# Recurrent layers, expert-choice MoE, attention and token-choice MoE

A Trainium2 kernel in Tile, and a series of changes to it. Each change is traced through the code, then its result is given.

The kernel runs three recurrent layers, an expert-choice MoE layer, an attention layer and a token-choice MoE layer over 4096 tokens that stay in SBUF in `x_ext`. In the last layer four groups of eight token chunks are routed, and GpSimd scatters each token row into `rows` in DRAM: expert `e` owns 4224 rows starting at `e * LT`, and 128 rows of `none` follow the end of its list. Vector operations then build `tab`, from which `load` takes a row base, a weight row and a reload flag for each of 143 tiles. Each tile of 128 rows is transposed, passed through its expert's weights and added by an accumulating scatter into `acc[t % 2]`. The token scatters are declared free of order among themselves in group `lists`, and a memset of `full`, made dependent on all of them, is declared the fence of that group.

## The inputs

The reference program's inputs, by name, type and shape:

~~~text
L0_attn_x: float32 [8, 512, 256]
L0_attn_conv_w: float32 [3, 256, 4]
L0_attn_conv_b: float32 [3, 256]
L0_attn_wr_w: float32 [3, 256, 256]
L0_attn_wr_b: float32 [3, 256]
L0_attn_wi_w: float32 [3, 256, 256]
L0_attn_wi_b: float32 [3, 256]
L0_attn_log_a: float32 [3, 256]
L0_attn_wo_w: float32 [3, 256, 256]
L0_attn_norm_w: float32 [3, 256]
L0_attn_norm_out_w: float32 [256]
L0_ffn_Wg: float32 [256, 8]
L0_ffn_W1: float32 [8, 256, 512]
L0_ffn_W2: float32 [8, 512, 256]
L1_attn_Wq: float32 [256, 256]
L1_attn_Wk: float32 [256, 256]
L1_attn_Wv: float32 [256, 256]
L1_attn_rel_table: float32 [511, 16]
L1_attn_gamma: float32 [256]
L1_attn_beta: float32 [256]
L1_ffn_router_w: float32 [256, 16]
L1_ffn_router_b: float32 [16]
L1_ffn_w1: float32 [16, 256, 512]
L1_ffn_b1: float32 [16, 512]
L1_ffn_w2: float32 [16, 512, 256]
L1_ffn_b2: float32 [16, 256]
~~~

## The kernel

This version passes the check below. Parts that the changes do not touch are left out, as marked.

~~~python
import math
from contextlib import ExitStack
import numpy as np
import concourse.bass as bass
import concourse.tile as tile
from concourse import mybir
from concourse.masks import make_identity
F32 = mybir.dt.float32
I32 = mybir.dt.int32
AF = mybir.ActivationFunctionType
ALU = mybir.AluOpType
AX = mybir.AxisListType
PSUM = bass.MemoryType.PSUM
P = 128
B, S, D = 8, 512, 256
T = B * S
NC = T // P
DC = D // P
NL, KCONV = 3, 4
F = 512
FC = F // P
E0, E1, TOPK = 8, 16, 4
CAP = T // E0
H, HD, HP = 16, 16, 32
LN_EPS, RMS_EPS, ATT_EPS = 1e-5, 1e-6, 1e-3
LOG_LO, CUM_LO = math.log(1e-7), -80.0
CB, WRB, WIB, LA, NRM, NPAR = 4, 5, 6, 7, 8, 9
RW = D + E1 + 4
NT1 = (T * TOPK + E1 * (P - 1)) // P
LT = T + P
NW = 3
WPK = DC * F + FC * D + FC + 4
def layernorm(nc, pool, dst, src, n, eps, name):
    st = pool.tile([P, n, 6], F32, tag=f"ln_st{n}", name=f"st_{name}")
    mv = pool.tile([P, n, 2], F32, tag=f"ln_mv{n}", name=f"mv_{name}")
    rs = pool.tile([P, n], F32, tag=f"ln_rs{n}", name=f"rs_{name}")
# ... lines 37 to 47 left out
def transpose_tokens(nc, psum, tag, ident, xT, x_tok, group):
    for dc in range(DC):
        ps = psum.tile([P, 4 * P], F32, tag=tag, name=f"tp_{group}_{dc}")
# ... lines 51 to 61 left out
def recurrent_layers(tc, x_tok, xT, ident, eps6, eps5, a):
    nc = tc.nc
    NB = 2
    W = NB * S
    NCH = W // P
    with ExitStack() as ctx:
        wp = ctx.enter_context(tc.tile_pool(name="rw", bufs=1))
        big = ctx.enter_context(tc.tile_pool(name="rbig", bufs=2))
        sm = ctx.enter_context(tc.tile_pool(name="rsm", bufs=2))
        psA = ctx.enter_context(tc.tile_pool(name="rpsA", bufs=2, space=PSUM))
        psB = ctx.enter_context(tc.tile_pool(name="rpsB", bufs=2, space=PSUM))
        psT = ctx.enter_context(tc.tile_pool(name="rpsT", bufs=2, space=PSUM))
        par = wp.tile([P, NL, DC, NPAR], F32, name="par")
# ... lines 75 to 81 left out
        for n in ("wr", "wi", "wo"):
            w[n] = wp.tile([P, NL, DC, D], F32, name=n)
# ... lines 84 to 87 left out
        nwb = wp.tile([P, D], F32, name="nwb")
        nc.scalar.dma_start(nwb, a["nw_last"].partition_broadcast(P))
        nob = wp.tile([P, D], F32, name="nob")
# ... lines 91 to 96 left out
        ones = wp.tile([P, 1], F32, name="ones")
        nc.vector.memset(ones, 1.0)
        hb = wp.tile([P, NL, DC, 2], F32, name="hb")
        nc.vector.tensor_scalar_mul(hb, par[:, :, :, WRB : WIB + 1], 0.5)
        la = par[:, :, :, LA]
        sp = wp.tile([P, NL, DC], F32, name="sp")
        lin = wp.tile([P, NL, DC], F32, name="lin")
# ... lines 104 to 110 left out
        neg4 = wp.tile([P, NL, DC], F32, name="neg4")
        pos4 = wp.tile([P, NL, DC], F32, name="pos4")
        neg8 = wp.tile([P, NL, DC], F32, name="neg8")
        mlim = wp.tile([P, NL, DC], F32, name="mlim")
        clim = wp.tile([P, NL, DC], F32, name="clim")
# ... lines 116 to 121 left out
        for l in range(NL):
            for q in range(T // W):
                tg = f"{l}_{q}"
                xc = big.tile([P, DC, W], F32, tag="xc", name=f"xc_{tg}")
# ... lines 126 to 137 left out
                R = big.tile([P, DC, W], F32, tag="R", name=f"R_{tg}")
                I = big.tile([P, DC, W], F32, tag="I", name=f"I_{tg}")
                for g, (wn, dst) in enumerate((("wr", R), ("wi", I))):
                    for oc in range(DC):
                        ps = psA.tile([P, W], F32, tag="gate", name=f"gate_{tg}_{g}_{oc}")
# ... lines 143 to 154 left out
                Q = big.tile([P, DC, W], F32, tag="Q", name=f"Q_{tg}")
                C = big.tile([P, DC, W], F32, tag="C", name=f"C_{tg}")
                En = big.tile([P, DC, W], F32, tag="E", name=f"E_{tg}")
# ... lines 158 to 190 left out
                Y = big.tile([P, NCH, D], F32, tag="Y", name=f"Y_{tg}")
                ss = sm.tile([P, NCH], F32, tag="ss", name=f"ss_{tg}")
                for c in range(0, NCH, 2):
                    ps = psB.tile([P, 2, D], F32, tag="wo", name=f"wo_{tg}_{c}")
# ... lines 195 to 204 left out
                    for j in range(2):
                        junk = sm.tile([P, D], F32, tag="junk", name=f"junk_{tg}_{c}_{j}")
# ... lines 207 to 211 left out
                if l < NL - 1:
                    for c in range(NCH):
                        nc.vector.tensor_scalar_mul(Y[:, c, :], Y[:, c, :], ss[:, c : c + 1])
                    for dc in range(DC):
                        for g in range(NCH // 4):
                            ps = psT.tile([P, 512], F32, tag="tp", name=f"tp_{tg}_{dc}_{g}")
# ... lines 218 to 228 left out
                ss2 = sm.tile([P, NCH], F32, tag="ss2", name=f"ss2_{tg}")
                for c in range(NCH):
# ... lines 231 to 233 left out
                    junk = sm.tile([P, D], F32, tag="junk", name=f"junk2_{tg}_{c}")
# ... lines 235 to 243 left out
                xs = x_tok[:, q * NCH : (q + 1) * NCH, :]
                nc.gpsimd.tensor_add(xs, xs, Y)
                layernorm(nc, sm, xs, xs, NCH, eps5, tg)
def experts(tc, ctx, pools, x_tok, xT, w1, w2, n, gate, bias=None):
    nc = tc.nc
    wp, hp, psH, psO = pools
    TB = 512
    for e in range(n):
        w1s = wp.tile([P, DC, F], F32, tag="w1", name=f"w1_{e}")
        nc.sync.dma_start(w1s, w1[e].rearrange("(dc p) f -> p dc f", p=P))
        w2s = wp.tile([P, FC, D], F32, tag="w2", name=f"w2_{e}")
        nc.sync.dma_start(w2s, w2[e].rearrange("(fc p) d -> p fc d", p=P))
        for t in range(T // TB):
            hT = hp.tile([P, FC, TB], F32, tag="hT", name=f"hT_{e}_{t}")
            for fc in range(FC):
                ps = psH.tile([P, TB], F32, tag="h", name=f"h_{e}_{t}_{fc}")
                for dc in range(DC):
# ... lines 261 to 266 left out
                    )
                if bias is None:
                    nc.scalar.activation(hT[:, fc, :], ps, AF.Gelu)
                else:
# ... lines 271 to 273 left out
            for c2 in range(TB // P // 2):
                po = psO.tile([P, 2, D], F32, tag="o", name=f"o_{e}_{t}_{c2}")
# ... lines 276 to 285 left out
                for j in range(2):
                    c = t * (TB // P) + 2 * c2 + j
                    nc.vector.scalar_tensor_tensor(
                        x_tok[:, c, :], po[:, j, :], gate(e, c), x_tok[:, c, :],
                        ALU.mult, ALU.add,
                    )
def expert_choice_gates(nc, rp, psR, ident, x_tok_T, a, G):
    NS = NC // 2
    wg = rp.tile([P, DC, E0], F32, name="wg")
    nc.sync.dma_start(wg, a["Wg"].rearrange("(dc p) e -> p dc e", p=P))
    blk = rp.tile([P, P], F32, name="blk")
    nc.sync.dma_start(blk, a["c_blk"])
    low = rp.tile([P, P], F32, name="low")
    nc.sync.dma_start(low, a["c_low"])
    lg = psR.tile([P, NC, E0], F32, tag="r", name="lg0")
# ... lines 301 to 306 left out
    ex = rp.tile([P, NC, E0], F32, name="ex0")
    st = rp.tile([P, NC], F32, name="st0")
    nc.vector.reduce_max(st, lg, AX.X)
    nc.vector.tensor_sub(ex, lg, st.unsqueeze(2).to_broadcast([P, NC, E0]))
    nc.scalar.activation(ex, ex, AF.Exp)
    nc.vector.reduce_sum(st, ex, AX.X)
    nc.vector.reciprocal(st, st)
    pr = rp.tile([P, 2, E0, NS], F32, name="pr0")
# ... lines 315 to 320 left out
    pt_ps = psR.tile([P, 2 * P], F32, tag="r", name="pt_ps")
# ... lines 322 to 325 left out
    pt = rp.tile([P, 2 * P], F32, name="pt")
    nc.vector.tensor_copy(pt, pt_ps)
    thr = rp.tile([P, 1], I32, name="thr")
    nc.vector.memset(thr, 0)
    for bit in range(29, -1, -1):
        cand = rp.tile([P, 1], I32, tag="cand", bufs=2, name=f"cand{bit}")
        nc.vector.tensor_single_scalar(cand, thr, 1 << bit, ALU.bitwise_or)
        hit = rp.tile([P, 2 * P], F32, tag="hit", bufs=2, name=f"hit{bit}")
        cnt = rp.tile([P, 1], F32, tag="cnt", bufs=2, name=f"cnt{bit}")
        nc.vector.tensor_scalar(
            hit, pt, cand.bitcast(F32), None, ALU.is_ge, ALU.add, accum_out=cnt
        )
        tot = psR.tile([P, 1], F32, tag="r", name=f"tot{bit}")
        nc.tensor.matmul(tot, blk, cnt, start=True, stop=True)
        ge = rp.tile([P, 1], I32, tag="ge", bufs=2, name=f"ge{bit}")
        nc.vector.tensor_single_scalar(ge, tot, float(CAP), ALU.is_ge)
        nc.vector.scalar_tensor_tensor(
            thr, ge, bit, thr, ALU.logical_shift_left, ALU.bitwise_or
        )
    thr_f = thr.bitcast(F32)
    sel = rp.tile([P, 2 * P], F32, name="sel")
    eq = rp.tile([P, 2 * P], F32, name="eq")
    rank = rp.tile([P, 2 * P], F32, name="rank")
    ngt = rp.tile([P, 1], F32, name="ngt")
    left = rp.tile([P, 1], F32, name="left")
    one = rp.tile([P, 1], F32, name="one")
    nc.vector.memset(one, 1.0)
    nc.vector.tensor_scalar(sel, pt, thr_f, None, ALU.is_gt, ALU.add, accum_out=ngt)
    nc.vector.tensor_scalar(eq, pt, thr_f, None, ALU.is_equal)
    nc.vector.tensor_tensor_scan(
        rank, one.to_broadcast([P, 2 * P]), eq, 0.0, ALU.mult, ALU.add
    )
    before = psR.tile([P, 1], F32, tag="r", name="before")
    nc.tensor.matmul(before, blk, ngt, start=True, stop=False)
    nc.tensor.matmul(before, low, rank[:, 2 * P - 1 : 2 * P], start=False, stop=True)
    nc.vector.tensor_scalar(left, before, -1.0, float(CAP), ALU.mult, ALU.add)
    nc.vector.scalar_tensor_tensor(eq, rank, left, eq, ALU.is_le, ALU.mult)
    nc.vector.tensor_add(sel, sel, eq)
    sl_ps = psR.tile([P, 2 * P], F32, tag="r", name="sl_ps")
# ... lines 365 to 368 left out
    sl = rp.tile([P, 2, E0, NS], F32, name="sl")
    nc.vector.tensor_copy(sl.rearrange("p j e s -> p (j e s)"), sl_ps)
    desc = rp.tile([P, E0, NS], F32, name="desc")
    for e in range(E0):
        nc.vector.memset(desc[:, e, :], float(E0 - e))
    for jh in range(2):
        Sj, Pj, Gj = sl[:, jh], pr[:, jh], G[:, jh]
        def across(op, src, dst):
            nc.vector.tensor_reduce(dst, src.rearrange("p e s -> p s e"), AX.X, op)
        def spread(v):
            return v.unsqueeze(1).to_broadcast([P, E0, NS])
        top = rp.tile([P, NS], F32, tag="top", bufs=2, name=f"top{jh}")
        wgt = rp.tile([P, NS], F32, tag="wgt", bufs=2, name=f"wgt{jh}")
        across(ALU.max, Sj, top)
        nc.vector.tensor_sub(Sj, spread(top), Sj)
        nc.vector.scalar_tensor_tensor(Pj, Sj, -4.0, Pj, ALU.mult, ALU.add)
        across(ALU.max, Pj, wgt)
        nc.vector.tensor_tensor(Sj, Pj, spread(wgt), ALU.is_equal)
        nc.vector.tensor_mul(Sj, Sj, desc)
        across(ALU.max, Sj, top)
        nc.vector.tensor_tensor(Sj, Sj, spread(top), ALU.is_equal)
        nc.vector.tensor_mul(Gj, Sj, spread(wgt))
def expert_choice_layer(tc, x_tok, xT, ident, eps5, a):
    nc = tc.nc
    with ExitStack() as ctx:
        rp = ctx.enter_context(tc.tile_pool(name="m0r", bufs=1))
        wp = ctx.enter_context(tc.tile_pool(name="m0w", bufs=2))
        hp = ctx.enter_context(tc.tile_pool(name="m0h", bufs=3))
        sm = ctx.enter_context(tc.tile_pool(name="m0s", bufs=2))
        psR = ctx.enter_context(tc.tile_pool(name="m0psR", bufs=2, space=PSUM))
        psH = ctx.enter_context(tc.tile_pool(name="m0psH", bufs=3, space=PSUM))
        psO = ctx.enter_context(tc.tile_pool(name="m0psO", bufs=3, space=PSUM))
        for g in range(NC // 4):
            transpose_tokens(nc, psH, "h", ident, xT, x_tok, g)
        G = rp.tile([P, 2, E0, NC // 2], F32, name="G0")
        expert_choice_gates(nc, rp, psR, ident, xT, a, G)
        def gate(e, c):
            return G[:, c % 2, e, c // 2 : c // 2 + 1]
        experts(tc, ctx, (wp, hp, psH, psO), x_tok, xT, a["W1"], a["W2"], E0, gate)
# ... lines 408 to 410 left out
def attention_layer(tc, x_tok, xT, ident, eps5, eps3, a):
    nc = tc.nc
    NQ = S // P
    VW = HD + 1
    with ExitStack() as ctx:
        wp = ctx.enter_context(tc.tile_pool(name="aw", bufs=1))
        qk = ctx.enter_context(tc.tile_pool(name="aqk", bufs=2))
        pp = ctx.enter_context(tc.tile_pool(name="ap", bufs=10))
        sm = ctx.enter_context(tc.tile_pool(name="as", bufs=2))
        wq = wp.tile([P, DC, H * HP], F32, name="wq")
        nc.sync.dma_start(wq, a["Wq"].rearrange("(dc p) o -> p dc o", p=P))
        wk = wp.tile([P, DC, H * HP], F32, name="wk")
        nc.sync.dma_start(wk, a["Wk"].rearrange("(dc p) o -> p dc o", p=P))
        wv = wp.tile([P, DC, D], F32, name="wv")
        nc.sync.dma_start(wv, a["Wv"].rearrange("(dc p) o -> p dc o", p=P))
        bt = wp.tile([P, 8, P], F32, name="bt")
        nc.sync.dma_start(bt, a["bt"].rearrange("p (i y) -> p i y", i=8))
        gam = wp.tile([P, D], F32, name="gam")
        nc.sync.dma_start(gam, a["gamma"].partition_broadcast(P))
        bet = wp.tile([P, D], F32, name="bet")
        nc.sync.dma_start(bet, a["beta"].partition_broadcast(P))
        krow = wp.tile([P, 1], F32, name="krow")
        nc.sync.dma_start(krow, a["c_krow"])
        V = wp.tile([P, NC, H, VW], F32, name="V")
        AO = wp.tile([P, NC, D], F32, name="AO")
        nc.gpsimd.memset(V[:, :, :, HD : HD + 1], 1.0)
        with ExitStack() as pre:
            psT = pre.enter_context(tc.tile_pool(name="apsT", bufs=3, space=PSUM))
            psV = pre.enter_context(tc.tile_pool(name="apsV", bufs=3, space=PSUM))
            for g in range(NC // 4):
                transpose_tokens(nc, psT, "t", ident, xT, x_tok, g)
                for c in range(4 * g, 4 * g + 4, 2):
                    ps = psV.tile([P, 2, D], F32, tag="o", name=f"v_{c}")
# ... lines 444 to 452 left out
            for h in range(H):
                bh = sm.tile([P, 7, 8, HD], F32, tag="bh", name=f"bh_{h}")
                y0 = 4 * (15 - h)
                for wdw in range(7):
                    nc.gpsimd.tensor_copy(bh[:, wdw], bt[:, :, y0 + wdw : y0 + wdw + 61 : 4])
                bhf = bh.rearrange("p w i j -> p w (i j)")
                ps = psV.tile([P, NQ, B, HD], F32, tag="o", name=f"bv_{h}")
# ... lines 460 to 473 left out
        psA = ctx.enter_context(tc.tile_pool(name="apsA", bufs=3, space=PSUM))
        psB = ctx.enter_context(tc.tile_pool(name="apsB", bufs=3, space=PSUM))
        psO = ctx.enter_context(tc.tile_pool(name="apsO", bufs=1, space=PSUM))
        psM = ctx.enter_context(tc.tile_pool(name="apsM", bufs=1, space=PSUM))
        po = psO.tile([P, S], F32, name="po")
        nc.vector.memset(po, 0.0)
        nmx = [wp.tile([P, NQ, 4, HP], F32, name=f"nmx{i}") for i in range(2)]
        for t in nmx:
            nc.gpsimd.memset(t, 0.0)
        units = [(b, g) for b in range(B) for g in range(H // 4)]
        qTs, kTs, qAs, pes = {}, {}, {}, {}
        def proj(u, n):
            b, g = units[u]
            wt = (wq, wk)[n]
            ps = psM.tile([P, S], F32, tag="m", name=f"qk_{u}_{n}")
# ... lines 489 to 493 left out
            if n == 0:
                qTs[u] = qk.tile([P, S], F32, tag="qT", name=f"qT_{u}")
                nc.scalar.mul(qTs[u], ps, D ** -0.5)
            else:
                kTs[u] = qk.tile([P, S], F32, tag="kT", bufs=3, name=f"kT_{u}")
                nc.scalar.activation(kTs[u], ps, AF.Identity, bias=krow)
        def scores(u, i):
            qc, pair = i // 2, i % 2
            for h4 in (2 * pair, 2 * pair + 1):
                r = slice(h4 * HP, (h4 + 1) * HP)
                ps = psA.tile([P, S], F32, tag="s", name=f"s_{u}_{i}_{h4}")
                nc.tensor.matmul(
                    ps, qTs[u][r, qc * P : (qc + 1) * P], kTs[u][r, :], start=True, stop=True
                )
                nc.vector.tensor_reduce(
                    nmx[u % 2][:, qc, h4, HD : HD + 1], ps, AX.X, ALU.max, negate=True
                )
        def maxima(u):
            ps = psM.tile([P, S], F32, tag="m", name=f"mx_{u}")
            for qc in range(NQ):
                nc.tensor.transpose(
                    ps[:, qc * P : (qc + 1) * P],
                    nmx[u % 2][:, qc].rearrange("p h r -> p (h r)"), ident,
                )
            qAs[u] = qk.tile([P, S], F32, tag="qA", name=f"qA_{u}")
            nc.vector.tensor_add(qAs[u], qTs[u], ps)
        def expo(u, i):
            kc, pair = i // 2, 1 - i % 2
            for h4 in (2 * pair, 2 * pair + 1):
                r = slice(h4 * HP, (h4 + 1) * HP)
                ps = psB.tile([P, S], F32, tag="t", name=f"t_{u}_{i}_{h4}")
                nc.tensor.matmul(
                    ps, kTs[u][r, kc * P : (kc + 1) * P], qAs[u][r, :], start=True, stop=True
                )
                pes[u, kc, h4] = pp.tile([P, S], F32, tag="pe", name=f"pe_{u}_{kc}_{h4}")
                nc.scalar.activation(pes[u, kc, h4], ps, AF.Exp)
        def weigh(u, kc):
            b, g = units[u]
            for h4 in range(4):
                nc.tensor.matmul(
                    po[h4 * HP : h4 * HP + VW, :], V[:, b * NQ + kc, 4 * g + h4, :],
                    pes.pop((u, kc, h4)), start=(kc == 0), stop=(kc == NQ - 1),
                )
        def finish(u):
            b, g = units[u]
            oT = qk.tile([P, S], F32, tag="oT", name=f"oT_{u}")
            nc.scalar.copy(oT, po)
            ps = psM.tile([P, NQ, 4, HP], F32, tag="m", name=f"ot_{u}")
# ... lines 542 to 545 left out
            den = sm.tile([P, NQ * 4], F32, tag="den", name=f"den_{u}")
            psf = ps.rearrange("p q h r -> p (q h) r")
            nc.vector.reciprocal(den, psf[:, :, HD])
            on = sm.tile([P, NQ, 4, HD], F32, tag="on", name=f"on_{u}")
# ... lines 550 to 553 left out
            dst = AO[:, b * NQ : (b + 1) * NQ, g * 4 * HD : (g + 1) * 4 * HD]
            nc.gpsimd.tensor_add(dst, dst, on.rearrange("p q h d -> p q (h d)"))
        U = len(units)
        proj(0, 0)
# ... lines 558 to 575 left out
        for g in range(NC // 8):
# ... lines 577 to 579 left out
            nc.vector.tensor_mul(ao, ao, gam.unsqueeze(1).to_broadcast([P, 8, D]))
            nc.gpsimd.tensor_add(xs, xs, bet.unsqueeze(1).to_broadcast([P, 8, D]))
            nc.vector.tensor_add(xs, xs, ao)
            layernorm(nc, sm, xs, xs, 8, eps5, f"ax_{g}")
def token_choice_layer(tc, x_ext, xT, ident, eps5, a, out):
    nc = tc.nc
    G = 8
    x_tok = x_ext[:, :, :D]
    with ExitStack() as ctx:
        rp = ctx.enter_context(tc.tile_pool(name="m1r", bufs=1))
        gp = ctx.enter_context(tc.tile_pool(name="m1g", bufs=2))
        hp = ctx.enter_context(tc.tile_pool(name="m1h", bufs=3))
        sm = ctx.enter_context(tc.tile_pool(name="m1s", bufs=2))
        psX = ctx.enter_context(tc.tile_pool(name="m1psX", bufs=2, space=PSUM))
        psH = ctx.enter_context(tc.tile_pool(name="m1psH", bufs=3, space=PSUM))
        psO = ctx.enter_context(tc.tile_pool(name="m1psO", bufs=3, space=PSUM))
        dram = ctx.enter_context(tc.tile_pool(name="m1d", bufs=1, space=bass.MemoryType.DRAM))
        rows = dram.tile([E1 * LT + P, RW], F32, name="rows1")
        acc = [dram.tile([T + P, D], F32, name=f"acc{i}") for i in range(2)]
        wr = rp.tile([P, DC, E1], F32, name="wr1")
        nc.sync.dma_start(wr, a["router_w"].rearrange("(dc p) e -> p dc e", p=P))
        rb = rp.tile([P, E1], F32, name="rb1")
        nc.sync.dma_start(rb, a["router_b"].partition_broadcast(P))
        b2 = rp.tile([E1, D], F32, name="b2")
        nc.sync.dma_start(b2, a["b2"])
        tri = rp.tile([P, P], F32, name="tri")
        nc.sync.dma_start(tri, a["c_tri"])
        iot = rp.tile([P, E1], F32, name="iot")
        nc.sync.dma_start(iot, a["c_iota"].partition_broadcast(P))
        off = rp.tile([P, E1], F32, name="off")
        nc.vector.tensor_scalar_mul(off, iot, float(LT))
        ones = rp.tile([P, P], F32, name="ones1")
        nc.vector.memset(ones, 1.0)
        zero = rp.tile([P, D], F32, name="zero1")
# ... lines 614 to 616 left out
        nc.sync.dma_start(acc[0][T : T + P, :], zero)
        nc.gpsimd.memset(x_ext[:, :, D + E1 :], 0.0)
        ids = x_ext[:, :, D + E1 : D + E1 + 1].bitcast(I32)
        nc.gpsimd.iota(ids, pattern=[[P, NC], [0, 1]], base=0, channel_multiplier=1)
        none = rp.tile([P, RW], F32, name="none")
        nc.gpsimd.memset(none, 0.0)
        nc.gpsimd.iota(
            none[:, D + E1 : D + E1 + 1].bitcast(I32), pattern=[[0, 1]], base=T, channel_multiplier=1
        )
        nc.sync.dma_start(rows[E1 * LT :, :], none)
        run = rp.tile([P, G + 1, E1], F32, name="run")
        nc.vector.memset(run[:, 0, :], 0.0)
        def to_list(place, row):
            ins = nc.gpsimd.indirect_dma_start(
                out=rows[:, :], out_offset=bass.IndirectOffsetOnAxis(ap=place, axis=0),
                in_=row, in_offset=None, bounds_check=E1 * LT - 1, oob_is_err=False,
            )
            tc.declare_no_dep(ins.ins, group="lists", reason="rows of their own")
            tc.add_to_no_dep_group("lists", ins.ins)
            scat.append(ins.ins)
        scat = []
        for g in range(NC // G):
            cs = slice(g * G, (g + 1) * G)
            for h in range(G // 4):
                transpose_tokens(nc, psH, "h", ident, xT, x_tok, g * G // 4 + h)
            lg = psX.tile([P, G, E1], F32, tag="x", name=f"lg1_{g}")
# ... lines 643 to 649 left out
            pr = gp.tile([P, G, E1], F32, tag="pr", name=f"pr1_{g}")
            st = gp.tile([P, G], F32, tag="st", name=f"st1_{g}")
            def spread(v):
                return v.unsqueeze(2).to_broadcast([P, G, E1])
            nc.vector.tensor_add(pr, lg, rb.unsqueeze(1).to_broadcast([P, G, E1]))
            nc.vector.reduce_max(st, pr, AX.X)
            nc.vector.tensor_sub(pr, pr, spread(st))
            nc.scalar.activation(pr, pr, AF.Exp)
            nc.vector.reduce_sum(st, pr, AX.X)
            nc.vector.reciprocal(st, st)
            nc.vector.tensor_mul(pr, pr, spread(st))
            m8 = gp.tile([P, G, 8], F32, tag="m8", name=f"m8_{g}")
            i8 = gp.tile([P, G, 8], mybir.dt.uint32, tag="i8", name=f"i8_{g}")
# ... lines 663 to 665 left out
            fi = gp.tile([P, G, TOPK], F32, tag="fi", name=f"fi_{g}")
            nc.vector.tensor_copy(fi, i8[:, :, :TOPK])
            hot = gp.tile([P, G * TOPK, E1], F32, tag="hot", name=f"hot_{g}")
            nc.vector.tensor_tensor(
                hot, iot.unsqueeze(1).to_broadcast([P, G * TOPK, E1]),
                fi.rearrange("p g k -> p (g k)").unsqueeze(2).to_broadcast([P, G * TOPK, E1]),
                ALU.is_equal,
            )
            M = gp.tile([P, G, E1], F32, tag="M", name=f"M_{g}")
            nc.vector.tensor_reduce(
                M, hot.rearrange("p (g k) e -> p g e k", k=TOPK), AX.X, ALU.add
            )
            C = x_ext[:, cs, D : D + E1]
            nc.vector.tensor_mul(pr, pr, M)
            nc.vector.reduce_sum(st, m8[:, :, :TOPK], AX.X)
            nc.vector.reciprocal(st, st)
            nc.vector.tensor_mul(C, pr, spread(st))
            for j in range(G):
                nc.vector.tensor_add(run[:, j + 1, :], run[:, j, :], M[:, j, :])
            rk = psX.tile([P, G, E1], F32, tag="x", name=f"rk_{g}")
            nc.tensor.matmul(rk, tri, M, start=True, stop=False)
            nc.tensor.matmul(rk, ones, run[:, :G, :], start=False, stop=True)
            nc.vector.tensor_add(pr, rk, off.unsqueeze(1).to_broadcast([P, G, E1]))
            nc.vector.tensor_copy(run[:, 0, :], run[:, G, :])
            nc.vector.tensor_mul(
                hot.rearrange("p (g k) e -> p g k e", k=TOPK),
                hot.rearrange("p (g k) e -> p g k e", k=TOPK),
                pr.unsqueeze(2).to_broadcast([P, G, TOPK, E1]),
            )
            nc.vector.reduce_sum(fi.rearrange("p g k -> p (g k)"), hot, AX.X)
            slot = rp.tile([P, G, TOPK], I32, name=f"slot_{g}")
            nc.vector.tensor_copy(slot, fi)
            for j in range(G):
                for k in range(TOPK):
                    to_list(slot[:, j, k : k + 1], x_ext[:, g * G + j, :])
            for h in range(G // 4):
                ps = psX.tile([E1, 4 * P], F32, tag="x", name=f"ct_ps{g}_{h}")
                for j in range(4):
                    nc.tensor.transpose(ps[:, j * P : (j + 1) * P], C[:, 4 * h + j, :], ident)
                ct = gp.tile([E1, 4 * P], F32, tag="ct", name=f"ct_{g}_{h}")
                nc.vector.tensor_copy(ct, ps)
                xb = gp.tile([P, 4, D], F32, tag="xb", name=f"xb_{g}_{h}")
                for c2 in range(2):
                    po = psO.tile([P, 2, D], F32, tag="o", name=f"b2_{g}_{h}_{c2}")
# ... lines 710 to 718 left out
        nps = psX.tile([P, E1], F32, tag="x", name="n_ps")
        nc.tensor.matmul(nps, ones, run[:, 0, :], start=True, stop=True)
        n = rp.tile([P, E1], F32, name="n1")
        nc.vector.tensor_copy(n, nps)
        nb_i = rp.tile([P, E1], I32, name="nb_i")
        nc.vector.tensor_scalar_add(nb_i, n, float(P - 1))
        nc.vector.tensor_single_scalar(nb_i, nb_i, 7, ALU.logical_shift_right)
        nb = rp.tile([P, E1], F32, name="nb")
        nc.vector.tensor_copy(nb, nb_i)
        cum = rp.tile([P, E1], F32, name="cum")
        nc.vector.tensor_tensor_scan(cum, ones[:, :E1], nb, 0.0, ALU.mult, ALU.add)
        tno = rp.tile([P, NT1], F32, name="tno")
        nc.sync.dma_start(tno, a["c_tile"].partition_broadcast(P))
        pno = rp.tile([P, 1], F32, name="pno")
        nc.sync.dma_start(pno, a["c_part"])
        def by_t(v):
            return v.unsqueeze(1).to_broadcast([P, NT1, E1])
        def by_e(v):
            return v.unsqueeze(2).to_broadcast([P, NT1, E1])
        end = rp.tile([P, E1], I32, name="end1")
        nc.vector.scalar_tensor_tensor(end, n, pno, off, ALU.add, ALU.add)
        for e in range(E1):
            to_list(end[:, e : e + 1], none)
        full = rp.tile([P, 1], F32, name="full")
        fence = nc.gpsimd.memset(full, 0.0).ins
        for ins in scat:
            tc.add_manual_dep(fence, ins.name, mybir.DependencyInfo(
                mybir.DependencyClass.Sync, mybir.DependencyReason.DATA), reason="lists")
        tc.declare_fence(fence, group="lists")
        big = rp.tile([P, NT1, E1], F32, name="big1")
        et = rp.tile([P, NT1], F32, name="et")
        blk = rp.tile([P, NT1], F32, name="blk1")
        nc.vector.tensor_tensor(big, by_t(cum), by_e(tno), ALU.is_le)
        nc.vector.reduce_sum(et, big, AX.X)
        nc.vector.tensor_mul(big, big, by_t(nb))
        nc.vector.reduce_sum(blk, big, AX.X)
        nc.vector.tensor_sub(blk, tno, blk)
        tab = rp.tile([P, NT1, 4], I32, name="tab")
        nc.vector.memset(tab, 1)
        nc.vector.tensor_scalar_mul(blk, blk, float(P))
        nc.vector.scalar_tensor_tensor(blk, et, float(LT), blk, ALU.mult, ALU.add)
        nc.vector.tensor_scalar_min(tab[:, :, 0], blk, float(E1 * LT))
        nc.vector.tensor_scalar(tab[:, :, 1], et, float(P), float(E1 * P - P), ALU.mult, ALU.min)
        nc.vector.tensor_tensor(
            tab[:, NW:, 2], et[:, NW:], et[:, : NT1 - NW], ALU.not_equal
        )
        ws = [rp.tile([P, WPK], F32, name=f"ws{i}") for i in range(NW)]
        xgs, regs, hTs = {}, {}, {}
        def load(t):
            base, wrow, new = (
                nc.values_load_multi_w_load_instructions(
                    tab[0:1, t, n : n + 1], engines=[mybir.EngineType.SP], min_val=0, max_val=hi,
                    skip_runtime_bounds_check_because="clamped where the table is made",
                )[1][0]
                for n, hi in enumerate((E1 * LT, E1 * P - P, 1))
            )
            xg = hp.tile([P, RW], F32, tag="xg", bufs=4, name=f"xg_{t}")
            nc.sync.dma_start(xg, rows[bass.ds(base, P), :])
            nc.sync.dma_start(
                ws[t % NW], a["w_pack"].rearrange("e p f -> (e p) f")[bass.ds(wrow, P), :],
                cond=new,
            )
            xgs[t] = xg
        def turn(t):
            xg = xgs[t]
            ps = psX.tile([P, DC, P], F32, tag="x", name=f"xp_{t}")
            for dc in range(DC):
                nc.tensor.transpose(ps[:, dc, :], xg[:, dc * P : (dc + 1) * P], ident)
            xq = hp.tile([P, DC, P], F32, tag="xq", name=f"xq_{t}")
            nc.vector.tensor_copy(xq, ps)
            xgs[t] = (xg, xq)
        def first(t):
            xg, xq = xgs[t]
            w = ws[t % NW]
            ps = psH.tile([P, FC, P], F32, tag="h", name=f"h_{t}")
            hT = hp.tile([P, FC, P], F32, tag="hT", name=f"hT_{t}")
# ... lines 795 to 804 left out
        def second(t):
# ... lines 806 to 808 left out
            ps = psO.tile([P, D], F32, tag="o", name=f"o_{t}")
# ... lines 810 to 814 left out
            gt = sm.tile([P, 1], F32, tag="gt", bufs=4, name=f"gt_{t}")
            junk = sm.tile([P, E1], F32, tag="junk", name=f"junk_{t}")
            nc.vector.scalar_tensor_tensor(
                junk, iot, et[:, t : t + 1], xg[:, D : D + E1], ALU.is_equal, ALU.mult,
                accum_out=gt,
            )
            y = hp.tile([P, D], F32, tag="y", bufs=4, name=f"y_{t}")
            nc.vector.tensor_scalar_mul(y, ps, gt)
            nc.gpsimd.indirect_dma_start(
                out=acc[t % 2][:, :],
                out_offset=bass.IndirectOffsetOnAxis(ap=xg[:, D + E1 : D + E1 + 1].bitcast(I32), axis=0),
                in_=y, in_offset=None, compute_op=ALU.add,
            )
        for t in range(3):
            load(t)
        turn(0)
        for t in range(NT1 + 1):
            if t < NT1:
                first(t)
            if t + 1 < NT1:
                turn(t + 1)
            if t > 0:
                second(t - 1)
                if t + 2 < NT1:
                    load(t + 2)
        for g in range(NC // 4):
            ys = []
            for i in range(2):
                yt = hp.tile([P, 4, D], F32, tag=f"f{i}", name=f"f{i}_{g}")
                nc.sync.dma_start(
                    yt, acc[i][g * 4 * P : (g + 1) * 4 * P, :].rearrange("(c p) d -> p c d", p=P)
                )
                ys.append(yt)
            nc.gpsimd.tensor_add(ys[0], ys[0], ys[1])
            layernorm(nc, sm, ys[0], ys[0], 4, eps5, f"m1_{g}")
            nc.sync.dma_start(
                out[g * 4 * P : (g + 1) * 4 * P, :].rearrange("(c p) d -> p c d", p=P), ys[0]
            )
def block(tc, a, out, stages=4):
    nc = tc.nc
    with tc.tile_pool(name="const", bufs=1) as cp:
        ident = cp.tile([P, P], F32, name="ident")
        make_identity(nc, ident)
        eps = {}
        for n, v in (("eps5", LN_EPS), ("eps6", RMS_EPS), ("eps3", ATT_EPS)):
            eps[n] = cp.tile([P, 1], F32, name=n)
            nc.vector.memset(eps[n], v)
        x_ext = cp.tile([P, NC, RW], F32, name="x_ext")
        x_tok = x_ext[:, :, :D]
        xT = cp.tile([P, DC, T], F32, name="xT")
        recurrent_layers(tc, x_tok, xT, ident, eps["eps6"], eps["eps5"], a)
# ... lines 866 to 869 left out
        if stages > 3:
            token_choice_layer(tc, x_ext, xT, ident, eps["eps5"], a, out)
        else:
            nc.sync.dma_start(out.rearrange("(c p) d -> p c d", p=P), x_tok)
def layouts(i):
    con = np.ascontiguousarray
    i = {k: np.asarray(v) for k, v in i.items()}
# ... lines 877 to 880 left out
    m["par"] = con(np.concatenate(
        [chan(i["L0_attn_" + n]) for n in ("conv_w", "conv_b", "wr_b", "wi_b", "log_a", "norm_w")],
        axis=3,
    ))
    for n in ("wr", "wi", "wo"):
# ... lines 886 to 892 left out
    m["Wv"], m["gamma"], m["beta"] = i["L1_attn_Wv"], i["L1_attn_gamma"], i["L1_attn_beta"]
    tab = i["L1_attn_rel_table"]
    row = 8 * np.arange(P)[None, None, :] + 7 + np.arange(8)[:, None, None] - np.arange(8)[None, :, None]
    m["bt"] = con(tab[np.minimum(row, tab.shape[0] - 1)].transpose(0, 3, 1, 2).reshape(P, 8 * P))
    m["router_w"], m["router_b"] = i["L1_ffn_router_w"], i["L1_ffn_router_b"]
    m["w_pack"] = con(np.concatenate([
# ... lines 899 to 901 left out
        np.zeros((E1, P, 4), i["L1_ffn_b1"].dtype),
    ], axis=2))
    m["b2"] = i["L1_ffn_b2"]
    p = np.arange(P)
    same = (p[:, None] // 16) == (p[None, :] // 16)
    m["c_tri"] = (p[:, None] < p[None, :]).astype(np.float32)
    m["c_iota"] = np.arange(E1, dtype=np.float32)
    m["c_tile"] = np.arange(NT1, dtype=np.float32)
    m["c_part"] = p.astype(np.float32).reshape(P, 1)
    m["c_krow"] = (p % HP == HD).astype(np.float32).reshape(P, 1)
    m["c_blk"] = same.astype(np.float32)
    m["c_low"] = (same & (p[:, None] < p[None, :])).astype(np.float32)
    return m
def kernel(**inputs):
    import concourse.bacc as bacc
    from concourse.bass_utils import run_bass_kernel_spmd
    nc = bacc.Bacc("TRN2", target_bir_lowering=False, num_devices=1)
    arrays, aps = {}, {}
    for name, v in layouts(inputs).items():
        arrays[f"in_{name}"] = np.ascontiguousarray(v)
        aps[name] = nc.dram_tensor(
            f"in_{name}", v.shape, mybir.dt.from_np(v.dtype), kind="ExternalInput"
        ).ap()
    out = nc.dram_tensor("out", (T, D), F32, kind="ExternalOutput").ap()
    with tile.TileContext(nc) as tc:
# ... lines 927 to 930 left out
~~~

## The check

Each version is built for the chip and then run in the instruction-level simulator with its race detector on. The run must end, and the outputs must be finite and agree with the reference within bounds. A version can fail by a data race (a PSUM bank conflict among them), a semaphore race, a deadlock, NaN or inf, wrong values, a read of memory that it has not written, or a refusal by the build. The simulator fills memory that was never written with NaN and refuses most reads of bytes that still belong to an earlier tile. Tile gives a tile its slot at its first write; tiles of one tag take their slots in the order in which the code first writes them, while other ready work may be reordered; a deadlock over slots is found when the kernel is built.

## Change 1, to the kernel above

~~~diff
--- before.py
+++ after.py
@@ -735,16 +735,6 @@
             return v.unsqueeze(1).to_broadcast([P, NT1, E1])
         def by_e(v):
             return v.unsqueeze(2).to_broadcast([P, NT1, E1])
-        end = rp.tile([P, E1], I32, name="end1")
-        nc.vector.scalar_tensor_tensor(end, n, pno, off, ALU.add, ALU.add)
-        for e in range(E1):
-            to_list(end[:, e : e + 1], none)
-        full = rp.tile([P, 1], F32, name="full")
-        fence = nc.gpsimd.memset(full, 0.0).ins
-        for ins in scat:
-            tc.add_manual_dep(fence, ins.name, mybir.DependencyInfo(
-                mybir.DependencyClass.Sync, mybir.DependencyReason.DATA), reason="lists")
-        tc.declare_fence(fence, group="lists")
         big = rp.tile([P, NT1, E1], F32, name="big1")
         et = rp.tile([P, NT1], F32, name="et")
         blk = rp.tile([P, NT1], F32, name="blk1")
~~~

The change removes the 16 scatters of `none` to the rows at `end`, together with the memset of `full`, its manual dependencies on `scat` and its fence on group `lists`. Two things are to be checked: whether every row of `rows` that `load` fetches has been written, and whether each such fetch waits for the scatters made by `to_list`.

Two kinds of writers of `rows` remain: 4 * 32 = 128 token scatters and the store of `none` at `rows[E1 * LT :, :]`. List `e` therefore fills exactly n rows from `e * 4224`. `nb_i` adds 127 and shifts right by 7, which rounds n up to whole blocks, and `load` always fetches `rows[bass.ds(base, P), :]`, 128 rows. In the last block of a list whose n is not a multiple of 128, only n mod 128 rows have a writer. The removed scatters at `end` were what covered rows n to n + 127.

The fetches in `load` come after all scatters in the code, and the removed memset of `full` was the fence that stood for group `lists`. Their order cannot rescue the tail: with all 128 scatters finished, no instruction has written those rows.

The first list whose n is not a multiple of 128 thus makes `load` read NaN out of `rows`. On a chip the stale bytes would serve as gates and as row numbers into `acc`, so the harm is real there too.

Verdict: it produces NaN or inf.

Result: the version produced NaN or inf.

~~~text
NonfiniteError: rows1_11128 has 25668 nan elements, 72.65625%
~~~

## Change 2, to the kernel above

~~~diff
--- before.py
+++ after.py
@@ -756,9 +756,8 @@
         tab = rp.tile([P, NT1, 4], I32, name="tab")
         nc.vector.memset(tab, 1)
         nc.vector.tensor_scalar_mul(blk, blk, float(P))
-        nc.vector.scalar_tensor_tensor(blk, et, float(LT), blk, ALU.mult, ALU.add)
-        nc.vector.tensor_scalar_min(tab[:, :, 0], blk, float(E1 * LT))
-        nc.vector.tensor_scalar(tab[:, :, 1], et, float(P), float(E1 * P - P), ALU.mult, ALU.min)
+        nc.vector.scalar_tensor_tensor(tab[:, :, 0], et, float(T), blk, ALU.mult, ALU.add)
+        nc.vector.tensor_scalar_mul(tab[:, :, 1], et, float(P))
         nc.vector.tensor_tensor(
             tab[:, NW:, 2], et[:, NW:], et[:, : NT1 - NW], ALU.not_equal
         )
~~~

The change computes `tab[:, :, 0]` as `et` times `T` plus `blk`, and `tab[:, :, 1]` as `et` times `P`, both without a minimum. Two things are to be checked: whether the bases in `tab` match the list starts in `off` by which `rows` is filled, and whether both columns stay within the limits `load` declares for tiles past the last list.

`off` is `iot` times `float(LT)`, so list `e` was scattered to rows from `e * 4224`. The new base is `et * T + blk`, hence `e * 4096` plus 128 per block. Expert 0 agrees at base 0. The first tile of expert 1, t = `nb[0]`, gets base 4096, which lies in expert 0's region. Rows there are written only up to n[0] + 127, so all 128 rows fetched are unwritten unless expert 0 was chosen by at least 3969 of 4096 tokens; the average list has 1024. `load` therefore takes a whole block of NaN from `rows`. A chip would use stale bytes as gates and row numbers.

Past the last list `et` is 16 and `blk` is at most 14 blocks. The base is then at most 65536 + 1792 = 67328, within 67584, yet it points into expert 15's region and misses the `none` rows. The weight row is 16 * 128 = 2048, above the declared 1920 and past `w_pack`'s 2048 rows. This second fault belongs to tiles from `cum[15]` on, after expert 1's first tile.

Verdict: it produces NaN or inf.

Result: the version produced NaN or inf.

~~~text
NonfiniteError: rows1_11128 has 35328 nan elements, 100%
~~~

## Change 3, to the kernel above

~~~diff
--- before.py
+++ after.py
@@ -738,13 +738,11 @@
         end = rp.tile([P, E1], I32, name="end1")
         nc.vector.scalar_tensor_tensor(end, n, pno, off, ALU.add, ALU.add)
         for e in range(E1):
-            to_list(end[:, e : e + 1], none)
-        full = rp.tile([P, 1], F32, name="full")
-        fence = nc.gpsimd.memset(full, 0.0).ins
-        for ins in scat:
-            tc.add_manual_dep(fence, ins.name, mybir.DependencyInfo(
-                mybir.DependencyClass.Sync, mybir.DependencyReason.DATA), reason="lists")
-        tc.declare_fence(fence, group="lists")
+            nc.gpsimd.indirect_dma_start(
+                out=rows[:, :],
+                out_offset=bass.IndirectOffsetOnAxis(ap=end[:, e : e + 1], axis=0),
+                in_=none, in_offset=None, bounds_check=E1 * LT - 1, oob_is_err=False,
+            )
         big = rp.tile([P, NT1, E1], F32, name="big1")
         et = rp.tile([P, NT1], F32, name="et")
         blk = rp.tile([P, NT1], F32, name="blk1")
~~~

The change issues the 16 scatters of `none` at `end` as plain indirect DMAs outside group `lists`, and removes the fence with its manual dependencies on `scat`. Two things are to be checked: whether the scatters of `none` are ordered against all other accesses of `rows`, and whether every read of `rows` in `load` waits for the scatters still declared in `lists`.

The 16 scatters of `none` name `out=rows[:, :]` and are not passed to `declare_no_dep`. Group `lists` lifts only the edges between its own members, the 128 token scatters. Each plain scatter is therefore ordered write after write behind all 128, behind the store to `rows[E1 * LT :, :]` and behind the plain scatters before it. Their rows do not touch a list either: `end` is `off` + n + p, and with n at most 4096 the last is 4223 = `LT - 1`.

`load` reads `rows[bass.ds(base, P), :]`, which overlaps the plain scatters' writes, so each read waits for their completion. A plain scatter is itself issued only after the 128 token scatters have completed. The Trainium skill, page "DMA: Bandwidth & Descriptors", makes the full completion count the proof that data has landed, and waits of that kind form both links of the chain.

The memset of `full` had no other use. The four `slot` tiles have names of their own in `rp`, so no buffer has to be handed on while the group has no fence.

Verdict: it passes the check.

Result: the version passed the check.
